# A change to a kernel

A Trainium2 kernel in Tile. Each change is traced through the code before it is run; then its result is given, and at the end why.

## The inputs

From the reference program:

~~~python
kernel_name = 'mk_conv_seq_d2_conv_nchw256_6d8f5b'
~~~

The reference program's inputs, by name, type and shape:

~~~text
x: float32 [4, 256, 64, 64]
L0_conv_wq: float32 [32, 256]
L0_conv_bq: float32 [32]
L0_conv_wk: float32 [32, 256]
L0_conv_bk: float32 [32]
L0_conv_wv: float32 [256, 256]
L0_conv_bv: float32 [256]
L0_conv_gamma: float32 [1]
L1_conv_gn1_w: float32 [256]
L1_conv_gn1_b: float32 [256]
L1_conv_f_w: float32 [96, 256]
L1_conv_f_b: float32 [96]
L1_conv_v_w: float32 [96, 256]
L1_conv_v_b: float32 [96]
L1_conv_proj_w: float32 [256, 96]
L1_conv_proj_b: float32 [256]
L1_conv_sim_alpha: float32 []
L1_conv_sim_beta: float32 []
L1_conv_ls1: float32 [256]
L1_conv_gn2_w: float32 [256]
L1_conv_gn2_b: float32 [256]
L1_conv_mlp_w1: float32 [1024, 256]
L1_conv_mlp_b1: float32 [1024]
L1_conv_mlp_w2: float32 [256, 1024]
L1_conv_mlp_b2: float32 [256]
L1_conv_ls2: float32 [256]
L1_conv_dw_w: float32 [256]
L1_conv_dw_g: float32 [256]
L1_conv_dw_b: float32 [256]
L1_conv_dw_m: float32 [256]
L1_conv_dw_v: float32 [256]
L1_conv_pw_w: float32 [256, 256]
L1_conv_pw_g: float32 [256]
L1_conv_pw_b: float32 [256]
L1_conv_pw_m: float32 [256]
L1_conv_pw_v: float32 [256]
~~~

## The kernel

This version passes the check below. Parts that the changes do not touch are left out, as marked.

~~~python
from contextlib import ExitStack
import concourse.bass as bass
import concourse.tile as tile
from concourse import mybir
from concourse.masks import make_identity
from concourse._compat import with_exitstack
F32 = mybir.dt.float32
F32R = mybir.dt.float32r
AF = mybir.ActivationFunctionType
ALU = mybir.AluOpType
AX = mybir.AxisListType
P = 128
B, C, H, W = 4, 256, 64, 64
N = H * W
KC = C // P
NB = 512
NBLK = N // NB
XT = 1024
D = 32
HEADS, HD = 4, 24
ED = HEADS * HD
HID = 4 * C
GN_EPS = 1e-5
# ... lines 24 to 30 stand in the diff
PAIR = slice(B11, B12 + 1), slice(B21, B22 + 1, 3)
PC = [
    "gn1_w", "gn1_b", "gn2_w", "gn2_b", "ls1", "proj_b", "ls2", "mlp_b2",
    "dw_w", "dw_g", "dw_b", "dw_m", "dw_v", "pw_g", "pw_b", "pw_m", "pw_v",
]
PV = {"b1": 0, "f_b": 8, "bq": 9, "bk": 10, "alpha": 11, "beta": 12, "gamma": 13}
NPV = 14
K_H4, K_H64, K_BD, K_POOL = 0, 4, 68, 164
NK = 676
@with_exitstack
def attention_then_cluster_block(
    ctx: ExitStack,
    tc: tile.TileContext,
    x: bass.AP,
    wqk: bass.AP,
    wv: bass.AP,
    wfv: bass.AP,
    wproj: bass.AP,
    w1: bass.AP,
    w2: bass.AP,
    wpw: bass.AP,
    pc: bass.AP,
    pv: bass.AP,
    bv: bass.AP,
    v_b: bass.AP,
    consts: bass.AP,
    out: bass.AP,
):
    nc = tc.nc
    PSUM = bass.MemoryType.PSUM
    const = ctx.enter_context(tc.tile_pool(name="const", bufs=1))
    big = ctx.enter_context(tc.tile_pool(name="big", bufs=1))
    spool = ctx.enter_context(tc.tile_pool(name="spool", bufs=3 + SLOTS))
    swap = ctx.enter_context(tc.tile_pool(name="swap", bufs=1))
    work = ctx.enter_context(tc.tile_pool(name="work", bufs=2))
    small = ctx.enter_context(tc.tile_pool(name="small", bufs=2))
    ps_s = ctx.enter_context(tc.tile_pool(name="ps_s", bufs=2, space=PSUM))
    ps_a = ctx.enter_context(tc.tile_pool(name="ps_a", bufs=1, space=PSUM))
    ps_m = ctx.enter_context(tc.tile_pool(name="ps_m", bufs=2, space=PSUM))
    dram = ctx.enter_context(tc.tile_pool(name="dram", bufs=2, space=bass.MemoryType.DRAM))
    def everywhere(dst, rows, name):
        d = dram.tile([NB], F32, tag="row", name=f"row_{name}")
        nc.sync.dma_start(out=d.rearrange("(a b) -> a b", b=D), in_=rows)
        nc.sync.dma_start(out=dst, in_=d.partition_broadcast(P))
    def load_x(b, t, dma=nc.sync):
        xb = x[b].rearrange("(k p) h w -> p k (h w)", p=P)
        xt = spool.tile([P, KC, XT], F32, tag="s", name=f"x_{b}_{t}")
        for k in range(KC):
            dma.dma_start(out=xt[:, k, :], in_=xb[:, k, t * XT : (t + 1) * XT])
        return xt
# ... lines 81 to 95 left out
    for r in range(RG):
# ... lines 97 to 113 left out
    def load_mix(b):
        own_w["mix"] = swap.tile([P, KC, 2, 2 * ED + 32], F32, tag="mix", name=f"mix_{b}")
        for f in range(2):
            nc.sync.dma_start(
                out=own_w["mix"][:, :, f, 16 : 16 + 2 * ED],
                in_=wfv.rearrange("(k p) m -> p k m", p=P),
            )
# ... lines 121 to 123 left out
    def load_rest():
        load_mix("first")
# ... lines 126 to 141 left out
    nc.vector.tensor_tensor(left, ident, avg, ALU.subtract)
# ... lines 143 to 164 left out
    def load_mlp(b):
        w1_s = own_w["w1"] = swap.tile([P, KC, HID], F32, tag="w1", name=f"w1_{b}")
        w2_s = own_w["w2"] = swap.tile([P, HID // P, C], F32, tag="w2", name=f"w2_{b}")
        nc.sync.dma_start(out=w1_s, in_=w1.rearrange("(k p) m -> p k m", p=P))
        nc.sync.dma_start(out=w2_s, in_=w2.rearrange("(k p) m -> p k m", p=P))
        own_w["q"] = [
            w1_s[:, k, h * HID // 2 : (h + 1) * HID // 2] for k in range(KC) for h in range(2)
        ]
    def turn_mlp():
        _, w_cd, _, w_d = own_w["q"]
        nc.gpsimd.tensor_tensor(w_cd, w_cd, w_d, ALU.add)
        nc.gpsimd.tensor_scalar(w_d, w_d, -1.0, None, ALU.mult)
    def derived():
# ... lines 178 to 180 left out
        ):
# ... lines 182 to 184 left out
            nc.vector.tensor_tensor(e, par(b_), e, ALU.subtract)
# ... lines 186 to 192 left out
        for k in range(KC):
            nc.tensor.transpose(
                tps[:ED, k * P : (k + 1) * P], own_w["mix"][:, k, 0, 16 : 16 + ED], ident
# ... lines 196 to 232 left out
    def attention(b, xs, ys):
        own = {}
        stats = small.tile([P, 2 * NBLK, 6], F32, tag="stats", name=f"st1_{b}")
        cells = small.tile([P, KC, NBLK, 4], F32, tag="cells", name=f"cells_{b}")
        qs, ks, slots, mxs, accs, tops, rdens, ts = {}, {}, {}, {}, {}, {}, {}, {}
        def projected(which, i, ps):
            col = 1 if which == "k" else 0
            for k in range(KC):
                for r in range(RG):
# ... lines 242 to 248 left out
        def halves_of(which, i, hi, lo, ps, dma=nc.sync):
            col = 1 if which == "k" else 0
            if which not in own:
                own[which] = dram.tile([NBLK // RG, P, 4, NB], F32, tag=which, name=f"{which}_{b}")
            bias = bqk_s[:, col : col + 1]
            nc.scalar.activation(hi, ps, AF.Identity, bias=bias)
            nc.vector.scalar_tensor_tensor(
                lo, ps, bias, hi.bitcast(F32), ALU.add, ALU.subtract
            )
            rows = own[which][i]
            for c in range(4):
                part = hi if c in ((0, 2) if which == "k" else (0, 1)) else lo
                dma.dma_start(out=rows[:, c], in_=part.bitcast(F32))
        def stacked(which, nb):
            i, r = divmod(nb, RG)
            return own[which][i, r * D : (r + 1) * D].rearrange("d c n -> (d c) n")
        def staged(name, which, dma=nc.sync):
            st = spool.tile([P, 4, NB], F32R, tag="s", name=f"st_{b}_{name}")
            ps = ps_s.tile([P, 2, NB], F32, tag="s", name=f"pr_{b}_{name}")
            for j, (w, i) in enumerate(which):
                projected(w, i, ps[:, j])
            for j, (w, i) in enumerate(which):
                halves_of(w, i, st[:, 2 * j], st[:, 2 * j + 1], ps[:, j], dma)
        def halved(which, i):
            ps = ps_m.tile([P, NB], F32, tag="m", name=f"{which}p_{b}_{i}")
            parts = [
                big.tile([P, NB], F32R, tag="k", bufs=2, name=f"hl{j}_{which}_{b}_{i}")
                for j in range(2)
            ]
            projected(which, i, ps)
            halves_of(which, i, *parts, ps)
        vps = {}
        def v_half(i):
            if i == 0:
                own["v"] = big.tile([P, N // P, C], F32, tag="v", name=f"v_{b}")
            if i % 2 == 0:
                vps[0] = ps_m.tile([P, 2, C], F32, tag="m", name=f"vp_{b}_{i // 2}")
            o = (i * P) % XT
            for k in range(KC):
                nc.tensor.matmul(
                    vps[0][:, i % 2, :],
                    xs[i * P // XT][:, k, o : o + P],
                    wv_s[:, k, :],
                    start=(k == 0),
                    stop=(k == KC - 1),
                )
            if i % 2:
                nc.scalar.copy(own["v"][:, i - 1 : i + 1, :], vps[0])
        def v_pair(i):
            v_half(2 * i)
            v_half(2 * i + 1)
        def q_block(nb):
            qs[nb] = work.tile([P, NB], F32R, tag="q", name=f"q_{b}_{nb}")
            nc.sync.dma_start(out=qs[nb].bitcast(F32), in_=stacked("q", nb))
        def k_unit(u):
            g = u % GRP
            ks[u] = big.tile([P, NB], F32R, tag="k", bufs=2, name=f"k_{b}_{u}")
            nc.sync.dma_start(out=ks[u].bitcast(F32), in_=stacked("k", g))
        def begun(u):
# ... lines 308 to 314 stand in the diff
        def products(u, h):
            sc = ps_s.tile([P, 2, NB], F32, tag="s", name=f"sc_{b}_{u}_{h}")
            k_s = ks[u]
            for r in range(2):
                nc.tensor.matmul(
                    sc[:, r, :],
                    k_s[:, (2 * h + r) * P : (2 * h + r + 1) * P],
                    qs[u // GRP],
                    start=True,
                    stop=True,
                )
            return sc
        def tiles(t):
            return t.rearrange("p r (h n) -> p r h n", h=2)
        def kept(u, h, sc):
            nc.scalar.copy(slots[u][:, PAIR[h]].rearrange("p h r n -> p r h n"), tiles(sc))
        def half(u, h):
            nb, g = divmod(u, GRP)
            if h == 0:
                begun(u)
            sc = products(u, h)
            kept(u, h, sc)
            top = tops[nb]
            if g:
                return lambda: nc.vector.tensor_tensor(top, sc, top, ALU.max)
            if h:
                first = slots[u][:, PAIR[0]].rearrange("p h r n -> p r h n")
                return lambda: nc.vector.tensor_tensor(tiles(top), tiles(sc), first, ALU.max)
            return lambda: None
        def score(u, hooks=None, later=None):
            if hooks is None:
                for h in range(2):
                    half(u, h)()
                return
            begun(u)
            nb, g = divmod(u, GRP)
            s, top = slots[u], tops[nb]
            scs = [products(u, h) for h in range(2)]
            kept(u, 0, scs[0])
            hooks.append(lambda: kept(u, 1, scs[1]))
            def tile_of(h, i):
                return s[:, PAIR[h], i]
            def top_of(i):
                return top[:, i].rearrange("p (h n) -> p h n", h=2)
            for h in range(1 if g == 0 else 0, 2):
                for i in range(2):
                    later.append(
                        lambda h=h, i=i: nc.vector.tensor_tensor(
                            top_of(i), tile_of(0, i) if g == 0 else top_of(i), tile_of(h, i), ALU.max
                        )
                    )
        def fold(nb):
            top = tops[nb]
            nc.vector.tensor_tensor(top[:, 0], top[:, 0], top[:, 1], ALU.max)
        def across(nb, tag="w2"):
            top = tops.pop(nb)
            tp = ps_m.tile([P, 4, P], F32, tag="m", name=f"tt_{b}_{nb}")
            for j in range(4):
                nc.tensor.transpose(tp[:, j, :], top[:, 0, j * P : (j + 1) * P], ident)
            mx = small.tile([P, 4], F32, tag="mx", name=f"mx_{b}_{nb}")
            nc.vector.tensor_reduce(mx, tp, AX.X, ALU.max)
            dg = work.tile([P, 4, P], F32, tag=tag, bufs=1, name=f"dg_{b}_{nb}")
            nc.vector.tensor_tensor(
                dg,
                ident.unsqueeze(1).to_broadcast([P, 4, P]),
                mx.unsqueeze(2).to_broadcast([P, 4, P]),
                ALU.mult,
# ... lines 382 to 391 stand in the diff
                low[:, :16], flipped.rearrange("p (c n) -> p c n", n=D), AX.X, op
            )
            yield
            four = low[:D, D : D + 64].rearrange("p (r c) -> p r c", r=4)
            for r in range(4):
                copy(four[:, r], low[r * D : (r + 1) * D, :16])
            yield
            one = low[:D, 3 * D : 4 * D]
            nc.vector.tensor_reduce(
                one[:, :16], low[:D, D : D + 64].rearrange("p (r c) -> p c r", r=4), AX.X, op
            )
            yield one
        def rows(one, low, dst, name):
            nc.vector.transpose(low[:D, :D], one)
            everywhere(dst, low[:16, :D], name)
# ... lines 407 to 416 stand in the diff
            own["hold"] = ps_s.tile([P, 2, NB], F32, tag="s", name=f"hold_{b}")
            nc.tensor.matmul(
                own["hold"][:, 0], ones, dg.rearrange("p j n -> p (j n)"), start=True, stop=True
            )
        def exps(u):
            s = slots[u]
            mb = own["hold"][:, 0].rearrange("p (h n) -> p h n", h=2).unsqueeze(2)
            for j in range(2):
                sh = s[:, PAIR[j]]
                nc.vector.tensor_tensor(sh, sh, mb.to_broadcast([P, 2, 2, QW]), ALU.subtract)
            if u % GRP < SEVEN:
                b12 = own["hold"][:, 1].rearrange("p (r n) -> p r n", r=2)
                nc.scalar.activation(b12, s[:, B12], AF.Exp)
                nc.scalar.activation(s[:, B11], s[:, B11], AF.Exp)
            else:
                nc.scalar.activation(s[:, PAIR[0]], s[:, PAIR[0]], AF.Exp)
            nc.scalar.activation(s[:, PAIR[1]], s[:, PAIR[1]], AF.Exp)
        def plus(out, x, y, op=ALU.add):
            nc.gpsimd.tensor_tensor(out, x, y, op)
        def factors(u):
            nb, g = divmod(u, GRP)
            s = slots[u]
            if g == 0:
                accs[nb] = work.tile([P, 2, 2, QW], F32, tag="acc", bufs=1, name=f"acc_{b}_{nb}")
            one, both = accs[nb][:, 0], accs[nb][:, 1]
            if g >= SEVEN:
                if g == SEVEN:
                    plus(both, both, one, ALU.subtract)
                for acc, q in ((both, B11), (one, B12), (both, B21), (one, B22)):
                    plus(acc, acc, s[:, q])
                return
            b12 = own["hold"][:, 1].rearrange("p (r n) -> p r n", r=2).unsqueeze(1)
            t31[u] = work.tile([P, 2, 2, QW], F32, tag="t13", name=f"t13_{b}_{u}")
            t4s[u] = work.tile([P, 2, QW], F32, tag="t4", bufs=1, name=f"t4_{b}_{u}")
            nc.vector.tensor_tensor(
                t31[u], s[:, B11 : B22 + 1 : 2], b12.to_broadcast([P, 2, 2, QW]), ALU.add
            )
            plus(s[:, B12], t31[u][:, 1], s[:, B11])
            plus(t4s[u], s[:, B12], s[:, B21])
            if g == 0:
                plus(both, s[:, B12], s[:, B21])
            else:
                plus(one, t31[u - 1][:, 1] if g == 1 else one, t31[u][:, 1])
                plus(both, both, t4s[u])
        def left(g):
            v = own["v"][:, RG * g : RG * (g + 1)].rearrange("p (j r) (h n) -> p j h r n", j=2, h=2)
            return v[:, 0, 0], v[:, 1, 0], v[:, 0, 1], v[:, 1, 1]
        def sums(g):
            if "sums" not in own:
                own["sums"] = [
                    spool.tile([P, GRP, 2, P], F32, tag="s", name=f"sum{j}_{b}") for j in range(3)
                ]
            a11, a12, a21, a22 = left(g)
            s2, s3, s4 = (t[:, g] for t in own["sums"])
            return [
                lambda: plus(s3, a21, a11, ALU.subtract),
                lambda: plus(a21, a22, a21, ALU.subtract),
                lambda: plus(s2, a21, a11),
                lambda: plus(s4, a12, s2, ALU.subtract),
            ]
        def weigh(u, av, part):
            g, s = u % GRP, slots[u]
            if g >= SEVEN:
                c = part // 2
                for t in (0, 1) if part % 2 == 0 else (2, 3):
                    apart = c == 1 and g == SEVEN and t == 0
                    for h in (slice(0, 1), slice(1, 2)) if apart else (slice(0, 2),):
                        nc.tensor.matmul(
                            av[2 + c].rearrange("p (h n) -> p h n", h=2)[:, h],
                            own["v"][:, RG * g + t, c * P : (c + 1) * P],
                            s[:, PAIR[t // 2], t % 2][:, h],
                            start=False,
                            stop=(g == GRP - 1 and t == RG - 1),
                        )
                return
            a11, a12, a21, a22 = left(g)
            s2, s3, s4 = (t[:, g] for t in own["sums"])
            terms = {
                1: (0, 0, a11, s[:, B11]),
                5: (0, 1, a21, t31[u][:, 0]),
                7: (1, 1, s3, t31[u][:, 1]),
                2: (2, 0, a12, s[:, B21]),
                6: (1, 0, s2, s[:, B12]),
                4: (3, 0, a22, t4s[u]),
                3: (2, 1, s4, s[:, B22]),
            }
            for i in ((1, 5), (7, 2), (6, 4), (3,))[part]:
                bank, half_, a, t = terms[i]
                for r in range(2):
                    nc.tensor.matmul(
                        av[bank][:, half_ * QW : (half_ + 1) * QW],
                        a[:, r],
                        t[:, r],
                        start=(g == 0 and r == 0 and i in (1, 7, 2, 4)),
                        stop=(g == SEVEN - 1 and r == 1 and i in (5, 6)),
                    )
        def gather(nb):
            acc = accs.pop(nb)
            rdens[nb] = work.tile([P, NB], F32, tag="rden", bufs=1, name=f"rden_{b}_{nb}")
            for h in range(2):
                plus(rdens[nb][:, h * QW : (h + 1) * QW], acc[:, 1 - h, 0], acc[:, 1 - h, 1])
        def clear(nb, av):
            t = ts[nb] = work.tile([P, 4, QW], F32, tag="t", bufs=1, name=f"t_{b}_{nb}")
            def two(bank):
                return bank.rearrange("p (h n) -> p h n", h=2)
            nc.scalar.activation(t[:, ::3], two(av[0]), AF.Identity, scale=pvc("gamma"))
            nc.scalar.activation(t[:, 1:3], two(av[1]), AF.Identity, scale=pvc("gamma"))
            plus(t[:, 1], t[:, 1], t[:, 0], ALU.subtract)
# ... lines 525 to 537 stand in the diff
            low = few[:, 2]
            flipped = few[:, 3:].rearrange("p a n -> p (a n)")
            steps = reduced(rdens[nb], flipped, low, ALU.add, nc.scalar.copy)
            next(steps)
            yield
            next(steps)
            yield
            one = next(steps)
            nc.vector.reciprocal(one[:, :16], one[:, :16])
            rows(one, low, rdens[nb], f"rd_{b}_{nb}")
            yield
        def over(nb):
            rden = rdens[nb].rearrange("p (h n) -> p h n", h=2).unsqueeze(2)
            return rden.to_broadcast([P, 2, 2, QW])
        def leave(nb):
            t = ts[nb].rearrange("p (h k) n -> p h k n", h=2)
# ... lines 554 to 563 stand in the diff
            ys.append(load_x(b, i))
        def back(i):
            t = own["back", i] = spool.tile([P, KC, XT], F32, tag="s", name=f"tb_{b}_{i}")
            nc.sync.dma_start(out=t, in_=own["t"][i].rearrange("p k b n -> p k (b n)"))
        def join(y, t, k):
            nc.vector.scalar_tensor_tensor(y, y, gbv[:, k : k + 1], t, ALU.add, ALU.add)
        def add(i):
            t = own.pop(("back", i))
            for k in range(KC):
                join(ys[i][:, k], t[:, k], k)
        def add_one(nb):
            t = ts.pop(nb)
            for k in range(KC):
                y = block(ys, k, nb).rearrange("p (h n) -> p h n", h=2)
                join(y, rows_of(t, k), k)
        def seen(nb):
            for c in range(KC):
                nc.vector.bn_stats(stats[:, 2 * nb + c, :], block(ys, c, nb))
        def pooled(nb):
            o = (nb % 2) * NB
            nc.vector.tensor_reduce(
                cells[:, :, nb, :],
                ys[nb // 2][:, :, o : o + NB].rearrange("p k (h a w) -> p k a h w", h=8, a=4),
                AX.XY,
                ALU.add,
            )
        units = NBLK * GRP
        dgs, t31, t4s = {}, {}, {}
        def alone():
            table(AF.Identity)
            for i in range(3):
                v_pair(i)
            staged("first", (("k", 0), ("q", 0)))
            k_unit(0)
            q_block(0)
            q_block(1)
            for i in range(3, 8):
                v_pair(i)
            for g in range(4):
                for f in sums(g):
                    f()
            for u in range(GRP):
                if u == 0:
                    staged("second", (("k", 1), ("q", 1)))
                hooks, maxima = [], []
                score(u, hooks, maxima)
                for f in hooks + maxima:
                    f()
                v_pair(u + GRP)
                if u % 2 and 4 + u // 2 < SEVEN:
                    for f in sums(4 + u // 2):
                        f()
                if u == 3:
                    load_rest()
            fold(0)
            dgs["dg"] = across(0)
            spread(0, dgs["dg"])
            exps(0)
            factors(0)
            score(GRP)
        def maximum():
            dgs["dg"] = across(0, "t")
        def first():
            spread(0, dgs["dg"])
# ... lines 628 to 642 stand in the diff
                todo.append(half(p, h))
                if h and p % GRP == GRP - 1:
# ... lines 645 to 662 stand in the diff
                        f()
# ... lines 664 to 688 stand in the diff
                weigh(u, av, 1)
# ... lines 690 to 714 stand in the diff
            two = ps_s.tile([P, 2, NB], F32, tag="s", name=f"den_{b}_{nb}")
            den, inv = two[:, 0], two[:, 1]
            for j in range(4):
                nc.tensor.matmul(
                    den[j * D : (j + 1) * D, :P],
                    ones[:, :D],
                    rdens[nb][:, j * P : (j + 1) * P],
# ... lines 722 to 728 stand in the diff
            for j in range(4):
                nc.tensor.matmul(
                    inv[:, j * P : (j + 1) * P],
                    ident[:, j * D : j * D + 1].to_broadcast([P, P]),
                    rec,
                    start=True,
                    stop=True,
                )
            nc.scalar.copy(rdens[nb], inv)
            fill(6)
            t = ts[nb].rearrange("p (h k) n -> p h k n", h=2)
            nc.vector.tensor_tensor(t, t, over(nb), ALU.mult)
            add_one(nb)
            seen(nb)
            return stats, cells, lambda: pooled(nb)
        parts = Parts()
        parts.ys, parts.alone, parts.weighting = ys, alone, weighting
        parts.factors, parts.sums = factors, [lambda g=g, i=i: sums(g)[i]() for g in range(SEVEN) for i in range(4)]
        parts.score, parts.fold, parts.q_block, parts.k_unit = score, fold, q_block, k_unit
        parts.maximum, parts.first, parts.exps = maximum, first, exps
        parts.projections = [lambda i=i: v_half(i) for i in range(N // P)]
        for i, f in (
            (27, lambda: halved("q", 1)),
            (20, lambda: halved("k", 1)),
            (14, lambda: halved("q", 0)),
            (13, lambda: halved("k", 0)),
        ):
            parts.projections[i:i] = [f]
        return parts
    h64_q = h64[:ED].rearrange("p (q h m) -> p q h m", q=4, h=HEADS)
    def cluster(b, ys, stats, cells, rest, fill, gelu, nxt, maxima, turn):
        pool = small.tile([P, KC, 4, 4], F32, tag="pool", bufs=1, name=f"pool_{b}")
        def pooling():
            rows = cells.rearrange("p k (r two) a -> p k r two a", two=2)
            nc.vector.tensor_tensor(pool, rows[:, :, :, 0], rows[:, :, :, 1], ALU.add)
            nc.vector.tensor_scalar(pool, pool, 1.0 / 256, None, ALU.mult)
        ga, gb = group_norm(b, "gn1", stats, fill, rest, pooling)
        xns, mix = {}, own_w["mix"]
        def norm(nb):
            xns[nb] = xn = work.tile(
                [P, KC, NB], F32, tag=("t", "acc")[nb % 2], bufs=1, name=f"xn1_{b}_{nb}"
            )
            for k in range(KC):
                dst = xn[:, k, :].rearrange("p (f h w) -> p f h w", f=2, h=8)
                src = block(ys, k, nb).rearrange("p (h f w) -> p f h w", h=8, f=2)
                a, s = ga[:, k : k + 1], gb[:, k : k + 1]
                if nb < 2 and k == 0:
                    nc.vector.tensor_scalar(dst, src, a, s, ALU.mult, ALU.add)
                else:
# ... lines 778 to 783 left out
        for k in range(KC):
            nc.tensor.matmul(
                pcen[:ED, :16],
                mix[:, k, 0, 16 : 16 + ED],
# ... lines 788 to 801 left out
        scr = work.tile([P, 2 * NB], F32, tag="top", bufs=1, name=f"scr_{b}")
# ... lines 803 to 827 left out
        for f, o in enumerate((0, 16 + 2 * ED)):
            nc.vector.tensor_tensor(
                mix[:, :, :, o : o + 16],
# ... lines 831 to 838 left out
        vf = [
            spool.tile([P, 2, 4, 2 * ED], F32, tag="s", name=f"vf_{b}_{i}") for i in range(4)
# ... lines 841 to 845 left out
        sim = spool.tile([P, 8, 4, 32], F32, tag="s", name=f"sim_{b}")
# ... lines 847 to 886 left out
        def heads(nb):
            fh, o = nb // 4, nb % 4
            f = vf[nb // 2][:, nb % 2, :, :ED]
            (nc.gpsimd if nb < NBLK - 1 else nc.vector).tensor_tensor(f, f, f, ALU.mult)
# ... lines 891 to 896 left out
        for nb in range(NBLK):
            fh, o = nb // 4, nb % 4
            if 1 < nb + 1 < NBLK:
# ... lines 900 to 902 left out
            xn = xns.pop(nb)
            ps = ps_s.tile([P, 2, 2, C], F32, tag="s", name=f"fv_{b}_{nb}")
            for j in range(4):
                g = j // 2
                for k in range(KC):
                    nc.tensor.matmul(
                        ps[:, g, j % 2, : 2 * ED + 16],
                        xn[:, k, j * P : (j + 1) * P],
                        mix[:, k, fh, 16 * g : 16 * g + 2 * ED + 16],
# ... lines 912 to 943 left out
        heads(NBLK - 1)
# ... lines 945 to 962 left out
        nc.scalar.copy(sums, agg_p[:, :ED])
# ... lines 964 to 967 left out
        def turned(hb):
# ... lines 969 to 975 left out
            nc.scalar.copy(sim_t[:, hb], tp)
# ... lines 977 to 997 left out
        nc.scalar.copy(g_s, gp[:, :C])
        fill(1)
        stats2 = small.tile([P, 2 * NBLK, 6], F32, tag="stats", name=f"st2_{b}")
        pieces = {}
        def seen(hb, c):
            for q in range(4):
                nc.vector.bn_stats(stats2[:, 4 * q + 2 * hb + c, :], pieces[hb, c, q])
# ... lines 1005 to 1043 left out
        seen(0, 0)
# ... lines 1045 to 1048 left out
        seen(0, 1)
        seen(1, 0)
        seen(1, 1)
# ... lines 1052 to 1059 left out
        copies.pop()()
        return stats2
    def late_block(b, y, gab):
        nb = NBLK - 1
        ob = out[b].rearrange("(k p) h w -> p k (h w)", p=P)
        held = {}
        def begin():
            held["x"] = spool.tile([P, 2, KC, NB], F32, tag="s", name=f"xl_{b}")
            held["y"] = spool.tile([P, 2, KC, NB], F32, tag="s", name=f"yl_{b}")
            for k in range(KC):
                nc.gpsimd.tensor_copy(held["y"][:, 0, k], y[k])
                nc.scalar.activation(
                    held["x"][:, 0, k],
                    y[k],
                    AF.Identity,
                    scale=gab[:, k : k + 1],
                    bias=gab[:, KC + k : KC + k + 1],
                )
            x = held["x"]
            nc.gpsimd.tensor_tensor(x[:, 1, 0], x[:, 0, 0], x[:, 0, 1], ALU.subtract)
        def hidden(j):
            return held["h", j // 4][:, j % 4]
        def first(j, k):
            if k == 0:
                if j % 4 == 0:
                    held["h", j // 4] = spool.tile([P, 4, NB], F32, tag="s", name=f"hl_{b}_{j}")
                held["p"] = ps_m.tile([P, NB], F32, tag="m", name=f"hlp_{b}_{j}")
            x = held["x"]
            nc.tensor.matmul(
                held["p"],
                own_w["w1"][:, k, j * P : (j + 1) * P],
# ... lines 1091 to 1099 left out
        def second(j, c):
            if j == 0:
                held["a", c] = ps_m.tile([P, NB], F32, tag="m", name=f"mol_{b}_{c}")
            nc.tensor.matmul(
                held["a", c],
                own_w["w2"][:, j, c * P : (c + 1) * P],
# ... lines 1106 to 1109 left out
            if j == HID // P - 1:
# ... lines 1111 to 1120 left out
                if c:
                    x = held["x"]
                    nc.gpsimd.tensor_tensor(held["y"][:, 1, 0], x[:, 1, 0], x[:, 1, 1], ALU.subtract)
# ... lines 1124 to 1147 left out
        return begin, todo, gelu
    h_n = HID // P // 2
    def quarters_w2():
        t = own_w["w2"]
        return t[:, :h_n, :P], t[:, h_n:, :P], t[:, :h_n, P:], t[:, h_n:, P:]
    def turn_w2(b, kept):
        a11, _, a21, a22 = quarters_w2()
        w7 = work.tile([P, h_n, P], F32, tag="rden", bufs=1, name=f"w2_7_{b}")
        nc.gpsimd.tensor_tensor(w7, a21, a11, ALU.subtract)
        s1 = work.tile([P, h_n, P], F32, tag="q", name=f"w2_1_{b}") if kept else a21
        nc.gpsimd.tensor_tensor(s1, a21, a22, ALU.subtract)
        s2 = work.tile([P, h_n, P], F32, tag="q", name=f"w2_2_{b}")
        nc.gpsimd.tensor_tensor(s2, s1, a11, ALU.subtract)
        return s1, s2, w7
    def mlp(b, ys, stats2, fill, nxt, blocks, turned, maxima):
        W_A, W_CD, W_B, W_D = own_w["q"]
        w2_s = own_w["w2"]
# ... lines 1165 to 1170 left out
        nc.gpsimd.tensor_tensor(w_abcd, W_CD, W_A, ALU.subtract)
        nc.gpsimd.tensor_tensor(w_bac, w_abcd, W_D, ALU.add)
        nc.gpsimd.tensor_tensor(w_bcd, W_B, w_abcd, ALU.subtract)
        few = swap.tile([P, h_n + 3, P], F32, tag="mix", name=f"w2_3_{b}")
        w3_s, (pw_bcd, pw_bac, pw_abcd) = few[:, :h_n], (few[:, h_n + i] for i in range(3))
# ... lines 1176 to 1182 left out
        def norm(nb, eng):
            pairs[nb] = pr = spool.tile([P, 2, KC, NB], F32, tag="s", name=f"xn2_{b}_{nb}")
# ... lines 1185 to 1193 left out
            def parts():
                rest = factors(eng, pr[:, 0], pr[:, 1])
                scaled(0)
                if nb == 0:
                    next(rest)
                scaled(1)
                yield
                yield from rest
            rest = parts()
            next(rest)
# ... lines 1204 to 1206 left out
        def last(nb, beside, eng):
            zs = pairs.pop(nb)
            eng.tensor_tensor(zs[:, 0, 1], zs[:, 1, 0], zs[:, 1, 1], ALU.subtract)
# ... lines 1210 to 1234 left out
        def factors(eng, src, dst):
            e, f, g, h = quarters(src)
            t2, t4, t3, _ = quarters(dst)
            yield eng.tensor_tensor(f, f, e, ALU.subtract)
            yield eng.tensor_tensor(t2, h, f, ALU.subtract)
            yield eng.tensor_tensor(t3, e, t2, ALU.subtract)
            yield eng.tensor_tensor(t4, t2, g, ALU.subtract)
        def left_factors():
            yield nc.gpsimd.tensor_tensor(pw_abcd, pw_q[1], pw_q[0], ALU.subtract)
            yield nc.gpsimd.tensor_tensor(pw_bac, pw_abcd, pw_q[3], ALU.add)
            yield nc.gpsimd.tensor_tensor(pw_bcd, pw_q[2], pw_abcd, ALU.subtract)
        for _ in norm(0, nc.vector):
# ... lines 1247 to 1249 left out
        def second(nb, acc, hs, j):
            for i, c in ((0, 0), (1, 0), (1, 1), (0, 1)):
                jj = j + h_n * i
                yield nc.tensor.matmul(
# ... lines 1254 to 1259 left out
        def second_by_seven(nb, acc, hs, j, own, ahead):
            h1, h2, h3, h4 = quarters(hs)
            one, end = j == 0, j == h_n - 1
# ... lines 1263 to 1267 left out
            if j == 1:
                next(own, None)
            yield q(x, 1, w3_s, h4, one)
            nc.gpsimd.tensor_tensor(h4, h2, h4, ALU.add)
            nc.gpsimd.tensor_tensor(h2, h2, h1, ALU.subtract)
            yield q(x, 0, a12_s, h3, stop=end)
            yield q(y, 0, a11_s, h1, one, end)
            nc.gpsimd.tensor_tensor(h1, h1, h4, ALU.subtract)
# ... lines 1276 to 1278 left out
            if j == 1:
                for _ in own:
# ... lines 1281 to 1284 left out
            yield q(z, 0, w7_s, h4, one)
            yield q(z, 1, s1_s, h2, stop=end)
            yield q(w, 0, s2_s, h1, one)
            yield q(w, 1, a22_s, h3, stop=end)
        def early(nb, acc):
            yb = block(ys, 0, nb)
            nc.scalar.copy(quarters(pairs[nb][:, 1])[0], acc[1][:, :HB])
            nc.vector.scalar_tensor_tensor(yb, acc[0], par("ls2", 0), yb, ALU.mult, ALU.add)
        def first(nb, j, todo, slots, meanwhile=lambda: None):
# ... lines 1294 to 1303 left out
        def pointwise(nb):
            zs = pairs.pop(nb)
            outs, spent = quarters(zs[:, 1]), quarters(zs[:, 0])
            dst = outs[0], spent[0], spent[2], outs[3]
            def done(i, src):
# ... lines 1309 to 1313 left out
            seven(f"{nb}_pw", ws, zs[:, 1], zs[:, 0], dst, done, iter(()), (0,) * 4)
        def seven(n, ws, src, sums, dst, act, todo, slots, meanwhile=lambda: None):
# ... lines 1316 to 1321 left out
            def plus(dst, ps, term):
                nc.vector.tensor_tensor(dst, ps, term, ALU.add)
                if drips:
                    drips.pop(0)()
            def mo(i):
                for _ in range(slots[i]):
                    next(todo, None)
# ... lines 1329 to 1335 left out
            nc.scalar.copy(h1, p)
# ... lines 1337 to 1361 left out
        def finish(nb, acc):
# ... lines 1363 to 1379 left out
            own = pairs[nb][:, 1]
            d1, d2, d3, d4 = quarters(own)
# ... lines 1382 to 1387 left out
            drips.append(lambda: scaled(y0, own[:, 0], 0))
# ... lines 1389 to 1399 left out
        def hook():
            while hooks:
                hooks.pop(0)()
        def rest():
            if maxima:
                maxima.pop(0)()
        acc, todo, slots = None, iter(()), (0,) * 4
        own = ahead = iter(())
        at = {(u, 3): u for u in range(1, 7)} | {(7, 2): 7}
        if blocks < NBLK:
            at |= {(6, 1): 6, (6, 2): 7}
            del at[6, 3]
        for nb in range(blocks):
            end = nb == blocks - 1
            for j in range(4):
# ... lines 1415 to 1425 left out
                if nxt and nb:
                    for _ in range(2 if j == 0 else 1):
                        if nxt.sums:
                            nxt.sums.pop(0)()
                if j == 0:
# ... lines 1431 to 1441 left out
                    elif nxt:
                        nc.sync.dma_start(
                            out=a21_s, in_=w2.rearrange("(k p) m -> p k m", p=P)[:, :h_n, P:]
                        )
                        nxt.q_block(1)
                elif j == 1:
# ... lines 1448 to 1450 left out
                    if not end:
                        ahead = norm(nb + 1, nc.gpsimd)
                        if nb:
                            own = factors(nc.gpsimd, pairs[nb - 1][:, 1], pairs[nb - 1][:, 0])
                        else:
                            own = left_factors()
                elif j == 2 and nb and not end:
                    pointwise(nb - 1)
                scored = nxt and (nb, j) in at
                if scored:
                    copies = []
                    nxt.score(at[nb, j], copies, maxima)
                    copies.pop()()
# ... lines 1464 to 1466 left out
                else:
                    todo = second_by_seven(nb, acc, hs, j, own, ahead)
# ... lines 1469 to 1471 left out
                    elif j == 2 and nb:
                        slots = (3, 1, 0, 3)
        for _ in range(2):
            next(todo)
# ... lines 1476 to 1481 left out
        for _ in todo:
# ... lines 1483 to 1490 left out
        if blocks < NBLK:
            y = []
            for k in range(KC):
                y.append(work.tile([P, NB], F32, tag=f"w{k}", bufs=1, name=f"y_{b}_{k}"))
                nc.gpsimd.tensor_copy(y[k], block(ys, k, NBLK - 1))
# ... lines 1496 to 1498 left out
    def filler(todo):
        def fill(n):
            for _ in range(min(n, len(todo))):
                todo.pop(0)()
        return fill
    with tc.manual_schedule():
# ... lines 1505 to 1507 left out
        for b in range(B):
            xs1 = []
            nxt = attention(b + 1, xs1, []) if b + 1 < B else None
            def next_x():
                if nxt:
                    xs1.append(load_x(b + 1, len(xs1)))
            begin, todo, gelu = late or (
# ... lines 1515 to 1519 left out
            stats, cells, rest = here.weighting(
                next_x, fill, (lambda: None) if b else derived, begin
# ... lines 1522 to 1529 left out
            late = mlp(b, here.ys, stats2, fill, nxt, NBLK - (b == B - 2), turned, maxima)
            here = nxt
def _laid_out(i):
# ... lines 1533 to 1562 left out
    return {
# ... lines 1564 to 1568 left out
        "w1": T(l1["mlp_w1"]),
        "w2": T(l1["mlp_w2"]),
# ... lines 1571 to 1577 left out
def kernel(**inputs):
# ... lines 1579 to 1587 left out
    args.append(nc.dram_tensor("out_0", (B, C, H, W), F32, kind="ExternalOutput").ap())
# ... lines 1589 to 1592 left out
~~~

## The check

Each version is built for the chip and then run in the instruction-level simulator with its race detector on. The run must end, and the outputs must be finite and agree with the reference within bounds. A version can fail by a data race, a semaphore race, a deadlock, NaN or inf, wrong values, a read of memory that it has not written, or a refusal by the build. The simulator fills memory that was never written with NaN and refuses most reads of bytes that still belong to an earlier tile. Tile gives a tile its slot at its first write; tiles of one tag take their slots in the order in which the code first writes them, while other ready work may be reordered; a deadlock over slots is found when the kernel is built.

## Change 1, to the kernel above

~~~diff
--- before.py
+++ after.py
@@ -24,7 +24,7 @@
 BN_EPS = 1e-3
 L2_EPS = 1e-12
 RG, GRP = 4, N // NB
-LEAD, SLOTS = 10, 10
+LEAD, SLOTS = 11, 10
 SEVEN = 7
 QW = NB // 2
 B21, B11, B12, B22 = range(4)
@@ -308,7 +308,9 @@
             nb, g = divmod(u, GRP)
             if u + 1 < units:
                 k_unit(u + 1)
-            pool, tag = (swap, "w1") if u % (SLOTS + 1) == SLOTS else (spool, "s")
+            pool, tag = {SLOTS: (swap, "w1"), SLOTS + 1: (swap, "w2")}.get(
+                u % (SLOTS + 2), (spool, "s")
+            )
             slots[u] = pool.tile([P, 4, 2, QW], F32, tag=tag, name=f"s_{b}_{u}")
             if g == 0:
                 tops[nb] = work.tile([P, 2, NB], F32, tag="top", bufs=1, name=f"top_{b}_{nb}")
@@ -382,10 +384,10 @@
             )
             return dg
         def spare():
-            if "w2" not in own:
-                own["w2"] = swap.tile([P, 7, P], F32, tag="w2", name=f"few_{b}")
-                nc.gpsimd.memset(own["w2"][:, :3], 0.0)
-            return own["w2"]
+            if "few" not in own:
+                own["few"] = swap.tile([P, 7, P], F32, tag="mix", name=f"few_{b}")
+                nc.gpsimd.memset(own["few"][:, :3], 0.0)
+            return own["few"]
         def reduced(src, flipped, low, op, copy=nc.vector.tensor_copy):
             nc.vector.transpose(flipped, src)
             nc.vector.tensor_reduce(
@@ -407,10 +409,15 @@
         def highest(nb):
             top = tops.pop(nb)
             low = spare()[:, nb % 2]
-            *_, one = reduced(top[:, 0], top[:, 1], low, ALU.max)
+            steps = reduced(top[:, 0], top[:, 1], low, ALU.max, nc.scalar.copy)
+            next(steps)
+            yield
+            next(steps)
+            yield
+            one = next(steps)
             mb = work.tile([P, NB], F32, tag="w2", bufs=1, name=f"mr_{b}_{nb}")
             rows(one, low, mb, f"mx_{b}_{nb}")
-            return mb
+            yield mb
         def known(mb):
             nc.scalar.copy(own["hold"][:, 0], mb)
         def spread(nb, dg):
@@ -525,13 +532,15 @@
             plus(t[:, 3], t[:, 1], t[:, 3], ALU.subtract)
             plus(t[:, 1], t[:, 1], t[:, 2])
             plus(t[:, 2], t[:, 2], t[:, 3])
-        def complete(nb, av):
+        def complete(nb, av, c):
             t = ts[nb]
             for dst, src, op in (
-                (t[:, ::3], av[2].rearrange("p (h n) -> p h n", h=2), ALU.add),
-                (t[:, 1], av[3][:, :QW], ALU.subtract),
-                (t[:, 2], av[3][:, QW:], ALU.add),
-            ):
+                ((t[:, ::3], av[2].rearrange("p (h n) -> p h n", h=2), ALU.add),),
+                (
+                    (t[:, 1], av[3][:, :QW], ALU.subtract),
+                    (t[:, 2], av[3][:, QW:], ALU.add),
+                ),
+            )[c]:
                 nc.vector.scalar_tensor_tensor(dst, src, pvc("gamma"), dst, ALU.mult, op)
         def total(nb):
             few = spare()
@@ -554,10 +563,10 @@
             nc.gpsimd.tensor_tensor(t, t, over(nb), ALU.mult)
             if "t" not in own:
                 own["t"] = dram.tile([NBLK // 2, P, KC, 2, NB], F32, tag="t", name=f"att_{b}")
-            if nb < NBLK - 2:
-                t = ts.pop(nb)
-                for k in range(KC):
-                    nc.sync.dma_start(out=own["t"][nb // 2][:, k, nb % 2], in_=rows_of(t, k))
+        def sent(nb):
+            t = ts.pop(nb)
+            for k in range(KC):
+                nc.sync.dma_start(out=own["t"][nb // 2][:, k, nb % 2], in_=rows_of(t, k))
         def rows_of(t, k):
             return t[:, ::3] if k == 0 else t[:, 1:3]
         def load(i):
@@ -628,15 +637,11 @@
         at = {}
         def due_at(u, part, p, h):
             at.setdefault((u, part), []).append((p, h))
-        for u in range(6, units - LEAD):
-            due_at(u, 0, u + LEAD, 0)
-            due_at(u, 2, u + LEAD, 1)
-        for i in range(8 if b else 7):
-            q = (14 * i + 10) // 5, (14 * i + 17) // 5
-            if not b:
-                q = 3 * i + 2, (6 * i + 7) // 2
+        for p in range(GRP + (b == 0), units):
+            i = p - GRP - (b == 0)
+            q = ((14 * i + 10) // 5, (14 * i + 17) // 5) if b else (3 * i + 2, (6 * i + 7) // 2)
             for h in range(2):
-                due_at(*divmod(q[h], RG), GRP + i + (b == 0), h)
+                due_at(*divmod(max(q[h], RG * (p - LEAD) + 2 * h), RG), p, h)
         def due(u, part):
             todo = []
             for p, h in at.get((u, part), ()):
@@ -645,18 +650,20 @@
                     todo.append(lambda nb=p // GRP: fold(nb))
             return todo
         def weighting(next_x, fill, early, begin):
-            mb, av, den = None, None, iter(())
+            mb, av, den, peak = None, None, iter(()), iter(())
             def tail(u):
                 for at_u, f in (
-                    (units - 10, lambda: (load(0), back(0))),
-                    (units - 9, lambda: load(1)),
-                    (units - 8, lambda: (add(0), back(1), load(2))),
-                    (units - 7, lambda: (seen(0), pooled(0), seen(1), load(3))),
-                    (units - 6, lambda: (pooled(1), add(1), back(2))),
-                    (units - 5, lambda: (seen(2), pooled(2), next_x(), next_x())),
-                    (units - 4, lambda: (seen(3), pooled(3), add(2), load_mix(b), next_x(), b == B - 1 and load_mlp(b))),
-                    (units - 3, lambda: (seen(4), pooled(4), seen(5), add_one(6), next_x(), begin())),
-                    (units - 2, lambda: (pooled(5), seen(6), pooled(6), b < B - 1 and load_mlp(b))),
+                    (units - 11, lambda: (load(0), back(0))),
+                    (units - 10, lambda: load(1)),
+                    (units - 9, lambda: (add(0), back(1), load(2))),
+                    (units - 8, lambda: (seen(0), pooled(0), seen(1), load(3))),
+                    (units - 7, lambda: (pooled(1), add(1), back(2))),
+                    (units - 6, lambda: (seen(2), pooled(2))),
+                    (units - 5, lambda: (seen(3), pooled(3), add(2), next_x(), next_x())),
+                    (units - 4, lambda: (seen(4), pooled(4), load_mix(b), next_x())),
+                    (units - 4, lambda: b == B - 1 and load_mlp(b)),
+                    (units - 3, lambda: (seen(5), pooled(5), add_one(6), next_x(), begin())),
+                    (units - 2, lambda: (seen(6), pooled(6), b < B - 1 and load_mlp(b))),
                     (units - 1, lambda: b == B - 1 and turn_mlp()),
                 ):
                     if u == at_u:
@@ -664,25 +671,36 @@
             for u in range(units):
                 nb, g = divmod(u, GRP)
                 more = nb + 1 < NBLK
+                ripe = more and g == (5 if nb else 6)
                 if g == 0:
-                    av = [
+                    done, av = av, [
                         pool.tile([P, NB], F32, tag=tag, name=f"av{c}_{b}_{nb}")
                         for c, (pool, tag) in enumerate(
                             ((ps_a, "a0"), (ps_a, "a1"), (ps_m, "m"), (ps_m, "m"))
                         )
                     ]
                 maxima = due(u, 0)
-                if g == SEVEN:
-                    clear(nb, av)
                 if g == GRP - 1:
                     gather(nb)
                     if more:
                         known(mb)
+                if g == SEVEN:
+                    clear(nb, av)
                 if g + 1 < GRP or more:
                     exps(u + 1)
                 for f in maxima:
                     f()
-                next(den, None)
+                if nb and g == 0:
+                    complete(nb - 1, done, 1)
+                elif nb and g == 1:
+                    den = total(nb - 1)
+                    next(den)
+                elif nb and g == 2:
+                    next(den)
+                elif ripe:
+                    peak = highest(nb + 1)
+                    next(peak)
+                    next(peak)
                 weigh(u, av, 0)
                 for f in due(u, 1):
                     f()
@@ -690,25 +708,26 @@
                 maxima = due(u, 2)
                 if g + 1 < GRP or more:
                     factors(u + 1)
+                if ripe:
+                    mb = next(peak)
                 for f in maxima:
                     f()
                 weigh(u, av, 2)
                 for f in due(u, 3):
                     f()
                 if nb and g == 1:
-                    den = total(nb - 1)
                     next(den)
-                if nb and g == 4:
+                elif nb and g == 4:
                     leave(nb - 1)
-                if g == GRP - 3 and more:
-                    mb = highest(nb + 1)
+                elif nb and g == 5 and nb < NBLK - 1:
+                    sent(nb - 1)
                 weigh(u, av, 3)
                 if u == 1:
                     early()
                 if g == 3 and nb + 2 < NBLK:
                     q_block(nb + 2)
-                if g == GRP - 1 and more:
-                    complete(nb, av)
+                if g == GRP - 1:
+                    complete(nb, av, 0)
                 tail(u)
             nb = NBLK - 1
             table(AF.Sqrt)
@@ -722,7 +741,7 @@
                     start=True,
                     stop=True,
                 )
-            complete(nb, av)
+            complete(nb, av, 1)
             fill(2)
             rec = work.tile([P, P], F32, tag="top", bufs=1, name=f"rec_{b}_{nb}")
             nc.vector.reciprocal(rec, den[:, :P])
~~~

### Trace

1. Hunks in order.
 - `LEAD` goes from 10 to 11; SLOTS stays 10.
 - `begun`: the score tile rotates over 12 positions, 10 in spool "s", one in swap "w1", one in swap "w2".
 - `spare`: the helper tile moves from swap "w2" to swap "mix" and its key becomes `own["few"]`.
 - `highest`: becomes a generator with three steps, copying on ScalarE.
 - `complete`: split by `c` into av[2] and av[3] parts.
 - `leave`: its DMAs move to `sent`.
 - The `at` table is rebuilt from one formula.
 - `tail`: steps move.
 - `weighting`: `highest`, `total`, `complete`, `sent` and `gather` change places. The epilogue calls `complete(nb, av, 1)`.

2. Sizes and the score tile's new homes. A score tile is 4·2·256·4 = 8192 bytes per partition. w1 is 2·1024·4 = 8192 and w2 is 8·256·4 = 8192, so neither tag grows. few is 7·128·4 = 3584 bytes; mix is 2·2·224·4 = 3584. The space is unchanged.

3. Does a score in "w1" or "w2" outlive `load_mlp`? With u % 12, w1 holds u = 10, 22, 34, 46, 58 and w2 holds u = 11, 23, 35, 47, 59. The last reader of score 59 is `weigh(59, av, 3)`. `load_mlp(b)` comes in `tail(60)` for b = 3 and in `tail(62)` otherwise, so both tags are free in code order. `begin` of the late block comes at 61, after 60.

4. Does few in "mix" collide with the mix weights? In batch 0 `derived` runs by `early()` at u = 1, while few is first written by the memset inside `highest(1)` at u = 6. The last `total` is that of block 6; its steps run at u = 57, 57 and 58. `load_mix(b)` is in `tail(60)`. No new user falls between, and this place closes.

5. Live scores. In the steady part p = u + 11 begins at `(u, 0)`, and the slot it needs was that of p - 12 = u - 1, whose last `weigh` part precedes it. Ten spool scores and three sums make 13 = 3 + SLOTS. This agrees with the pool's bufs.

6. `complete(nb - 1, done, 1)` at g = 0 reads the old av[3]. New av tiles are only declared before it; the new bank 2 or 3 is first written in `weigh` parts 1 and 2 (terms 2 and 4), after it. `ts` has bufs 1: `clear(nb)` at g = 7 follows `sent(nb - 1)` at g = 5, or `add_one(6)` at u = 61 for the last block. `rdens`, also bufs 1, is written by `gather` at g = 7, after `leave` at g = 4. These orders hold.

7. q blocks under the new lead. p = 24 begins at u = 13 and `q_block(3)` is issued at u = 11. p = 16 in batch 0 begins at q = 23, that is (5, 3), after `q_block(2)` at u = 3. These reads have their writer.

8. The top tile. `tops[nb] = work.tile([P, 2, NB], F32, tag="top", bufs=1, ...)`: one slot. It is first written by the lambda that `half(p, 1)` returns for p % 8 == 0 (`tensor_tensor(tiles(top), tiles(sc), first, ALU.max)`). Question: does each block's first write of top come after the previous block's last read? That last read is in the first step of `reduced`, run by the first `next(peak)`: transpose of `top[:, 0]` into `top[:, 1]`, then a reduce of `top[:, 1]`.

9. Middle trip, nb = 1, u = 13 (g = 5, ripe). p = 24: 4·(24-11) = 52 gives (13, 0) for h = 0 and 54 gives (13, 2) for h = 1. `highest(2)` takes its first two steps before `weigh(u, av, 0)`. The lambda for p = 24, h = 1 runs in the part 2 maxima, after `mb = next(peak)`. Block 2 was folded with p = 23, h = 1 at (12, 2). This trip is ordered.

10. First block, batches 1 to 3, u = 6 (g = 6, ripe). p = 16 has i = 8: (112+10)//5 = 24, and (112+17)//5 = 25. So h = 0 is at (6, 0), returning an empty lambda, and h = 1 is at (6, 1), after the two steps of `peak`. The later third step reads only `low`. p = 15 is at 21 and 23, so its fold is at (5, 3), before u = 6. This trip is ordered too.

11. First block, batch 0. p starts at 9, so p = 16 has i = 7: 3·7+2 = 23, and (42+7)//2 = 24. The lower bounds are 20 and 22, so 23 and 24 stand: h = 0 at (5, 3), h = 1 at (6, 0). At u = 6, `maxima = due(u, 0)` calls `half(16, 1)`, whose lambda writes `tops[2]`. `for f in maxima: f()` runs it. Only afterwards does the chain reach `elif ripe:` and `peak = highest(nb + 1)`, which reads `tops[1]`.

12. Does anything free `tops[1]` earlier? It is filled by p = 8 to 15, with p = 15, h = 1 at (6·6+7)//2 = 21, (5, 1). Its only consumer is `highest(1)`, since `across` is called for block 0 alone. `ripe` is `g == 6` for nb = 0, so no call happens at g = 5. The previous version read it at g = 5, before p = 16 at u = 6.

13. Consequence: the first write of top_0_2 needs the single slot, whose release depends on the VectorE reads of top_0_1. Those reads are placed behind that same write on VectorE, and the code is under `tc.manual_schedule()`. That keeps VectorE's instructions in code order, so the reads cannot pass the waiting write. The wait is circular.

14. Forecast. The moved spare tile, the split `complete` and the score tiles in w1 and w2 close. The batch 0 order at u = 6 does not: one slot is asked for before its holder's last reads. It follows from fixed arithmetic, so it should appear as a slot deadlock when the kernel is built, before any value is computed.

Verdict before the run: it deadlocks (chance of passing: 5 in 100).

### Result

The version deadlocked.

~~~text
DeadlockException: Deadlock detected!
Tile top_0_2_793 (needed by I-808, InstTensorTensor from kernel.py::344) is waiting for a slot of tag 'top' of pool 'work' (bufs=1); all of that tag's slots are held by top_0_1_502.
Tile sc_0_17_0_828 (needed by I-829, InstMatmult from kernel.py::321) is waiting for a slot of tag 's' of pool 'ps_s' (bufs=2); all of that tag's slots are held by hold_0_485, sc_0_16_1_800.
If the tiles on a line above must be live at the same time, raise bufs= for their tag or give some of them another tag.
  line 1608, in kernel: with tile.TileContext(nc) as tc:
~~~

## Trying a fix

Step 11 found it. I-808 is the maximum that first writes top_0_2, issued from batch 0's (6, 0), while top_0_1 still holds the only "top" slot. The sc_0_17_0 line follows: sc_0_16_1 awaits that same maximum. The second half must come after `highest(1)` has read its top.

~~~diff
--- before.py
+++ after.py
@@ -640,5 +640,5 @@
         for p in range(GRP + (b == 0), units):
             i = p - GRP - (b == 0)
-            q = ((14 * i + 10) // 5, (14 * i + 17) // 5) if b else (3 * i + 2, (6 * i + 7) // 2)
+            q = ((14 * i + 10) // 5, (14 * i + 17) // 5) if b else (3 * i + 2, 3 * i + 4)
             for h in range(2):
                 due_at(*divmod(max(q[h], RG * (p - LEAD) + 2 * h), RG), p, h)
~~~

Unit 16's second half moves from 24 to 25, so it runs at (6, 1), after both early steps of `highest(1)`. Unit 15 then folds at 22, still before u = 6. Halves stay in order at distinct places: 23, 25, 26, 28, 29, 31, 32, 34. No tile is added. The remaining risk is a second fault hidden behind this one, in the moved tail or in left-out lines. Chance of passing: 84 in 100.

The patched version passed the check.

The run confirms that putting unit 16's second half at (6, 1), behind the early steps of `highest(1)`, removes the deadlock, and no second fault shows. The patched version was not run on a chip. The patch cures the fault but moves more than it must: batch 0's second halves of p = 9 to 15, 17 and 18 also come one part later. `LEAD` stays 11; no other place needs mending.

## Why change 1 failed

The rule comes from `bufs=1` on tag "top": each block's top tile can be written only after the last read of the one before it, so those reads must not stand behind that write on VectorE.

Before the change, `highest(nb + 1)` ran whole at g = 5 of each block, and in batch 0 unit 16 began only at u = 6. That distance kept the two apart.

On a chip. The build stops while the instructions are being ordered, so no program exists and nothing reaches a chip.

The trace in hindsight. Steps 11 to 13 decided it and hold: the recount puts the write ahead of the reads within one part. Step 8 is worded too widely: in batch 0, `alone` first writes block 0's top through the `later` lambdas of `score`, and `across` holds that tile's last reads, as step 12 half says; the pair that deadlocked is not affected. Step 10 rightly clears batches 1 to 3. Step 13 leaned on `tc.manual_schedule()` keeping code order, which no printed line defines; the message bears that out. The ps_s wait in the message's second line was not foreseen, but it follows from the first. The places closed in steps 2 to 6 also stand in the patched version, which touches only the formula behind the `at` table.

To carry over. When a change moves both the first write of a `bufs=1` tile and the last reads of its predecessor, compute the (unit, part) of each for every block, under each batch's formula. Then check that the reads come first, and where both fall in one part, follow the order of the calls inside it.
